# A change to a kernel

A Trainium2 kernel in raw Bass for eight cores. Each change is traced through the code before it is run; then its result is given, and at the end why.

## The inputs

From the reference program:

~~~python
kernel_name = 'mk_seq_postln_d1_jaxref_4096_18357c'
def setup_inputs(seed: int = 0):
    np.random.seed(seed)
    _w = jnp.asarray
    def _L0_attn_setup():
        import jax, jax.numpy as jnp
        import numpy as np
        NUM_HEADS = 32
        NUM_KV_HEADS = 8
        HEAD_DIM = 128
        HIDDEN = 4096
        BLOCK_SIZE = 16
        NUM_BLOCKS = 512
        BLOCKS_PER_REQ = 256
        B, S = (1, 2048)
        ROPE_BASE = 10000.0
        def _rope_cos_sin(seq_len, dim, dtype):
            inv_freq = 1.0 / ROPE_BASE ** (jnp.arange(0, dim, 2, dtype=jnp.float32) / dim)
            t = jnp.arange(seq_len, dtype=jnp.float32)
            freqs = jnp.outer(t, inv_freq)
            emb = jnp.concatenate([freqs, freqs], -1)
            return (jnp.cos(emb).astype(dtype), jnp.sin(emb).astype(dtype))
        def _rotate_half(x):
            d = x.shape[-1] // 2
            return jnp.concatenate([-x[..., d:], x[..., :d]], axis=-1)
        key = jax.random.key(seed)
        ks = jax.random.split(key, 6)
        sc = 0.02
        return {'hidden_states': jax.random.normal(ks[0], (B, S, HIDDEN), jnp.float32), 'k_cache': jax.random.normal(ks[1], (NUM_BLOCKS, NUM_KV_HEADS, BLOCK_SIZE, HEAD_DIM), jnp.float32), 'v_cache': jax.random.normal(ks[2], (NUM_BLOCKS, NUM_KV_HEADS, BLOCK_SIZE, HEAD_DIM), jnp.float32), 'Wq': jax.random.normal(ks[3], (HIDDEN, HIDDEN), jnp.float32) * sc, 'Wo': jax.random.normal(ks[4], (HIDDEN, HIDDEN), jnp.float32) * sc, 'block_table': jax.random.randint(ks[5], (BLOCKS_PER_REQ,), 0, NUM_BLOCKS, jnp.int32)}
    _L0_attn_in = _L0_attn_setup()
    def _L0_ffn_setup():
        import jax, jax.numpy as jnp
        import numpy as np
        UNITS = 4096
        INPUT_SIZE = 4096
        COMPRESSED = INPUT_SIZE * UNITS // 8
        key = jax.random.key(seed)
        k1, k2 = jax.random.split(key)
        x = jax.random.normal(k1, (2, 4096, INPUT_SIZE), dtype=jnp.float32)
        kernel = jax.random.randint(k2, (COMPRESSED,), -1, 2, dtype=jnp.int32).astype(jnp.int8)
        return {'x': x, 'kernel': kernel}
    _L0_ffn_in = _L0_ffn_setup()
    _d = {
        "L0_attn_hidden_states": _L0_attn_in["hidden_states"],
        "L0_attn_k_cache": _L0_attn_in["k_cache"],
        "L0_attn_v_cache": _L0_attn_in["v_cache"],
        "L0_attn_Wq": _L0_attn_in["Wq"],
        "L0_attn_Wo": _L0_attn_in["Wo"],
        "L0_attn_block_table": _L0_attn_in["block_table"],
        "L0_ffn_kernel": _L0_ffn_in["kernel"],
    }
    _x0 = _d["L0_attn_hidden_states"]
    _d["L0_attn_hidden_states"] = jax.random.normal(jax.random.fold_in(jax.random.key(seed), 1), (4, 4096, 4096), dtype=_x0.dtype)
    del _x0
    return _d
~~~

## The kernel

This version passes the check below. Lines that stand in the diff are not repeated here, as marked.

~~~python
import contextlib
import numpy as np
import ml_dtypes
import concourse.bass as bass
import concourse.mybir as mybir
from concourse.bass import IndirectOffsetOnAxis
from concourse.bass_utils import run_bass_kernel_spmd
F32 = mybir.dt.float32
BF16 = mybir.dt.bfloat16
I32 = mybir.dt.int32
I8 = mybir.dt.int8
AF = mybir.ActivationFunctionType
ALU = mybir.AluOpType
NCORES = 8
T = 2048
D = 4096
NH = 32
HD = 128
NKV = 8
NBLK, BS, NSEL = 512, 16, 256
HT = T // 2
NSTEP = 16
# ... lines 23 to 29 stand in the diff
EPS = 1e-5
SEQ = 4096
_NC_CACHE = None
def _host_tables(core):
    inv_freq = (np.float32(1.0) /
                np.power(np.float32(10000.0),
                         np.arange(0, HD, 2, dtype=np.float32) / np.float32(HD)))
    t = np.arange(SEQ, dtype=np.float32)
    freqs = np.outer(t, inv_freq).astype(np.float32)
    emb = np.concatenate([freqs, freqs], -1)
    cos = np.cos(emb).astype(np.float32)
    sin = np.sin(emb).astype(np.float32)
    off = (core % 2) * T
    cosT = np.ascontiguousarray(cos[off:off + T].T)
    sinT = np.ascontiguousarray(sin[off:off + T].T)
    sinT[64:] = -sinT[64:]
    return cosT.astype(ml_dtypes.bfloat16), sinT.astype(ml_dtypes.bfloat16)
def _staged_order():
    pro = ([("x", i) for i in range(4)] + [("wq", 0)] + [("x", i) for i in range(4, 8)]
           + [("wq", 1), ("k", 0), ("wq", 2)])
    heads = [[] for _ in range(64)]
    heads[0] = [("wq", 3), ("wq", 4)]
    heads[1] = [("k", 1), ("wq", 5)]
    heads[2] = [("wq", 6), ("wq", 7)]
    heads[3] = [("wq", 8), ("wq", 9)]
    for hd in range(4, 27):
        if hd % 4 == 1:
            heads[hd].append(("k", hd // 4 + 1))
            continue
        if hd % 4 == 2:
            heads[hd].append(("wq", hd + 5))
        if hd + 6 < 32:
            heads[hd].append(("wq", hd + 6))
    heads[28] = [("x", 8), ("x", 9)]
    heads[29] = [("x", 10), ("x", 11), ("x", 12)]
    heads[30] = [("x", 13), ("x", 14), ("x", 15), ("k", 8)]
    for hd in range(32, 64):
        heads[hd].append(("wo", hd - 32))
        if hd % 4 == 1 and hd // 4 + 1 < NSTEP:
            heads[hd].append(("k", hd // 4 + 1))
    return pro, heads
PRO, HEADS = _staged_order()
ITEM = {it: k for k, it in enumerate(PRO + [it for one in HEADS for it in one])}
STAGED = {}
_seen = [0, 0]
for _it, _k in ITEM.items():
    _seen[_k % 2] += 32 if _it[0] == "k" else 16
    STAGED[_it] = _seen[_k % 2]
def _moved(it):
    return 16 * (ITEM[it] // 2 + 1)
def _proj(u):
    if u >= 0 and u % NU == 1:
        u += 1
    if u < 992:
        return min(2048, 96 + 2 * (u + 1) + min(96, max(0, u - 31)))
    if u < 1024:
        return 2048 + 3 * (u - 991)
    return min(4096, 2144 + 2 * (u - 1023))
ROTATE = {}
for _u in range(UNITS):
    for _t in range(_proj(_u - 1) // 32, _proj(_u) // 32):
        ROTATE.setdefault(_u + 1, []).append(_t)
NV = 16
def _added(u):
    hd, j = divmod(u, NU)
    return NV * hd + max(1, j // 2)
def _sum_bank(hd, half):
# ... lines 97 to 116 stand in the diff
    def slot(it):
        return m.stg[ITEM[it] % 2]
    def transpose(it, out):
        e.wait_ge(m.d_stg[ITEM[it] % 2], STAGED[it])
        e.dma_start(out=out, in_=slot(it), transpose=True).then_inc(m.d_tr[ITEM[it] % 2], 16)
    def x_block(i):
        if i == 8:
            e.wait_ge(m.p_a, 64)
        o = (i % 8) * 128
        transpose(("x", i), m.xT.rearrange("p (c t) -> p c t", t=HT)[:, :, o:o + 128])
    def wq_block(n):
        if n >= 2:
            e.wait_ge(m.p_a, 2 * n - 2)
            e.wait_ge(m.d_wst[n % 2], 16 * min(n // 2, 16))
        if n < 32:
            transpose(("wq", n), m.wqT[n % 2].rearrange("p (c o) -> p c o", o=128))
        else:
            e.dma_start(out=m.wqT[n % 2], in_=m.wqTs[n - 32, :, :]).then_inc(m.d_wl[n % 2], 16)
    def wq_store(n):
        e.wait_ge(m.d_tr[ITEM["wq", n] % 2], _moved(("wq", n)))
        e.dma_start(out=m.wqTs[n, :, :], in_=m.wqT[n % 2]).then_inc(m.d_wst[n % 2], 16)
    def k_block(s):
        if s >= 2:
            e.wait_ge(m.p_s, 128 * (s - 1))
        transpose(("k", s), m.K[s % 2].rearrange("p (c q) -> p c q", q=128))
    def wo_block(i):
        if i:
            e.wait_ge(m.d_wos, 16 * i)
        transpose(("wo", i), m.wor.rearrange("p (c o) -> p c o", o=128))
    def wo_store(i):
        e.wait_ge(m.d_tr[ITEM["wo", i] % 2], _moved(("wo", i)))
        e.dma_start(out=m.woTs[i, :, :], in_=m.wor).then_inc(m.d_wos, 16)
    def cx_store(hd):
        s, h = divmod(hd, 4)
        head = (s % 8) * 4 + h
        t0 = (s // 8) * HT
        e.wait_ge(m.v_cx, hd + 1)
        e.dma_start(out=m.ctx_s[head, :, t0:t0 + HT], in_=m.ctxn[hd % 2]
                    ).then_inc(m.d_cx[hd % 2], 16)
    def tables(half):
        if half:
            e.wait_ge(m.v_ro, 64)
# ... lines 159 to 204 stand in the diff
    e.dma_start(out=m.konst[:, :], in_=m.konst_c).then_inc(m.d_const, 16)
    tables(0)
    for i in range(4):
        x_block(i)
    wq_block(0)
    for i in range(4, 8):
        x_block(i)
    wq_block(1)
    k_block(0)
    wq_store(0)
    wq_block(2)
    wq_store(1)
    wq_store(2)
    for hd in range(64):
        if hd < 28 and hd != 2:
            n = hd + 3 if hd == 0 else hd + 3 if hd == 1 else hd + 4
            wq_block(n)
            wq_store(n)
        if hd == 2:
            wq_block(5)
            wq_store(5)
        if hd in (28, 29):
            wq_block(hd + 4)
        if hd == 32:
            wq_block(34)
        if hd == 29:
            for i in range(8, 11):
                x_block(i)
            tables(1)
        if hd == 30:
            x_block(12)
            x_block(13)
        if hd:
            cx_store(hd - 1)
        if hd == 2:
            wq_block(6)
            wq_store(6)
        if hd == 29:
            x_block(11)
        if hd == 30:
            x_block(14)
            x_block(15)
        if 32 <= hd < 61:
            wq_block(hd + 3)
        if hd == 30:
            k_block(8)
        elif hd % 4 == 1 and hd // 4 + 1 < NSTEP and hd != 29:
            k_block(hd // 4 + 1)
        if hd >= 32:
            if hd > 32:
                wo_store(hd - 33)
            wo_block(hd - 32)
        if hd == 62:
            wo_load(0)
            wo_load(1)
# ... lines 260 to 291 stand in the diff
        kind, i = it
        if k >= 2:
            e.wait_ge(m.d_tr[k % 2], 16 * (k // 2))
        if kind != "k":
            src = {"x": m.x_in, "wq": m.wq_in, "wo": m.wo_in}[kind]
            e.dma_start(out=m.stg[k % 2], in_=src[i * 128:(i + 1) * 128, :]
                        ).then_inc(m.d_stg[k % 2], 16)
            return
        hk = i % NKV
        if i == 0:
            e.wait_ge(m.v_idx, 16)
        for b in range(2):
            e.indirect_dma_start(m.stg[k % 2][:, b * 2048:(b + 1) * 2048], None,
                                 m.kc_in.rearrange("b h r d -> (b h) (r d)"),
                                 IndirectOffsetOnAxis(m.idxh[:, b * 8 + hk:b * 8 + hk + 1], 0)
                                 ).then_inc(m.d_stg[k % 2], 16)
        if i >= 2:
            e.wait_ge(m.p_ctx, 128 * (i - 1))
        for b in range(2):
            e.indirect_dma_start(m.V[i % 2][:, b * 2048:(b + 1) * 2048], None,
# ... lines 312 to 326 stand in the diff
    sums_in = {6: 0, 7: 0}
    sums = 0
    def bank(b, n=512):
        return PA[:, b * 512:b * 512 + n]
    def project(k):
        a, c = divmod(k, 32)
        n, tt = divmod(a, 2)
        b = 6 + a % 2
        if c == 0:
            if tt == 0:
                if n < 32:
                    e.wait_ge(m.d_tr[ITEM["wq", n] % 2], _moved(("wq", n)))
                else:
                    e.wait_ge(m.d_wl[n % 2], 16 * ((n - 32) // 2 + 1))
            if n % 32 == 0:
                x0 = n // 4 + tt * 4
                for x in range(x0, x0 + 4):
                    e.wait_ge(m.d_tr[ITEM["x", x] % 2], _moved(("x", x)))
            if a >= 2:
                e.wait_ge(m.v_ro, a - 1)
            if sums_in[b]:
                e.wait_ge(m.a_sr, sums_in[b])
            in_bank[b] = a
        mm = e.matmul(bank(b), m.wqT[n % 2][:, c * 128:(c + 1) * 128],
                      m.xT[:, c * HT + tt * 512:c * HT + tt * 512 + 512],
                      start=(c == 0), stop=(c == 31))
        if c == 31:
            mm.then_inc(m.p_a, 1)
    def scores(u):
        s = u // 128
        hd, j = divmod(u, NU)
        if u % 128 == 0:
            e.wait_ge(m.d_tr[ITEM["k", s] % 2], _moved(("k", s)))
        if j == 0:
            e.wait_ge(m.v_q, 2 * hd + 2)
        if u >= 2:
            e.wait_ge(m.a_e, u - 1)
        kc = m.K[s % 2][:, j * 128:(j + 1) * 128]
        b = (u % 2) * 2
        q = m.qT[:, (hd % 4) * HT:(hd % 4 + 1) * HT]
        e.matmul(bank(b), kc, q[:, 0:512], start=True, stop=True)
        e.matmul(bank(b + 1), kc, q[:, 512:HT], start=True, stop=True
                 ).then_inc(m.p_s, 1)
    def context(u):
        s = u // 128
        hd, j = divmod(u, NU)
        if u % 128 == 0:
            e.wait_ge(m.d_v[s % 2], 32 * (s // 2 + 1))
        e.wait_ge(m.a_e, u + 1)
        if j == 0 and hd:
            e.wait_ge(m.a_cx, hd)
        vc = m.V[s % 2][:, j * 128:(j + 1) * 128]
        E = m.E[u % 14]
        e.matmul(bank(4), vc, E[:, 0:512], start=(j == 0), stop=(j == 31))
        e.matmul(bank(5), vc, E[:, 512:1024], start=(j == 0), stop=(j == 31)
                 ).then_inc(m.p_ctx, 1)
    def head_sums(hd, half):
        nonlocal sums
        b = _sum_bank(hd, half)
        e.wait_ge(m.v_acc, NV * (hd + 1))
        if in_bank[b] is not None:
            e.wait_ge(m.v_ro, in_bank[b] + 1)
        if sums_in[b]:
            e.wait_ge(m.a_sr, sums_in[b])
        sums += 1
        sums_in[b] = sums
# ... lines 393 to 429 stand in the diff
    e.wait_ge(m.d_const, 48)
    scores(0)
    for u in range(UNITS):
        hd, j = divmod(u, NU)
        if u + 1 < UNITS:
            scores(u + 1)
        if j == 0 and hd:
            context(u - 1)
        elif j == 2:
            context(u - 2)
            context(u - 1)
        elif j >= 3:
            context(u - 1)
        if hd and j in (9, 11):
            head_sums(hd - 1, j // 11)
        for k in range(_proj(u - 1), _proj(u)):
            project(k)
# ... lines 447 to 464 stand in the diff
        e.wait_ge(m.p_ctx, NU * (hd + 1))
        if hd:
            e.wait_ge(m.v_cx, hd)
        e.copy(m.cxf, PA[:, 2048:3072]).then_inc(m.a_cx, 1)
    def sums_row(hd, half):
        b = _sum_bank(hd, half)
        e.wait_ge(m.p_sum, 2 * hd + half + 1)
        if hd:
            e.wait_ge(m.v_cx, hd)
        e.copy(m.rcp[0:1, half * 512:(half + 1) * 512], PA[0:1, b * 512:b * 512 + 512]
               ).then_inc(m.a_sr, 1)
    def row_out(hd):
        e.wait_ge(m.a_sr, 2 * hd + 2)
        e.dma_start(out=m.sum_s[hd % 2:hd % 2 + 1, :], in_=m.rcp[0:1, :]).then_inc(m.d_r0, 16)
    def row_in(hd):
        e.wait_ge(m.d_r0, 16 * (hd + 1))
        e.dma_start(out=m.scol[:, :], in_=m.sum_s[hd % 2, :].rearrange("(p i) -> p i", i=8)
                    ).then_inc(m.d_r1, 16)
    def inverse_out(hd):
        e.wait_ge(m.v_rec, hd + 1)
        e.dma_start(out=m.inv_s[hd % 2, :].rearrange("(p i) -> p i", i=8), in_=m.rcol[:, :]
                    ).then_inc(m.d_r2, 16)
    def inverse_in(hd):
# ... lines 488 to 501 stand in the diff
        e.wait_ge(m.p_s, u + 1)
        if u >= 14:
            e.wait_ge(m.p_ctx, u - 13)
            e.wait_ge(m.v_acc, _added(u - 14))
        b = (u % 2) * 1024
        e.activation(m.E[u % 14], PA[:, b:b + 1024], AF.Exp, m.konst[:, 0:1], SCALE
                     ).then_inc(m.a_e, 1)
        if not hd:
            continue
        if j == 1:
            evacuate(hd - 1)
        if j in (10, 12):
            sums_row(hd - 1, j // 12)
        if j == 13:
            row_out(hd - 1)
        if j == 15:
            row_in(hd - 1)
        if j == 20:
            inverse_out(hd - 1)
        if j == 23:
            inverse_in(hd - 1)
    evacuate(63)
    sums_row(63, 0)
    sums_row(63, 1)
    row_out(63)
# ... lines 527 to 540 stand in the diff
    def rotate(a):
        b = 6 + a % 2
        t0 = (a % 2) * 512
        ps = PA[:, b * 512:b * 512 + 512]
        e.wait_ge(m.d_cs, 32 * (a // 64 + 1))
        e.wait_ge(m.p_a, a + 1)
        if a:
            e.wait_ge(m.v_q, a)
        e.tensor_mul(m.t1[0:64, :], ps[64:128, :], m.sin[64:128, t0:t0 + 512])
        e.tensor_mul(m.t1[64:128, :], ps[0:64, :], m.sin[0:64, t0:t0 + 512])
        e.tensor_mul(m.t2, ps, m.cos[:, t0:t0 + 512]).then_inc(m.v_ro, 1)
        n = a // 2
        o = (n % 4) * HT + t0
        if n >= 4 and t0 == 0:
            e.wait_ge(m.p_s, NU * (n - 3))
        e.wait_ge(m.v_ro, a + 1)
        e.tensor_add(m.qT[:, o:o + 512], m.t1, m.t2).then_inc(m.v_q, 1)
    def add_pair(hd, g):
        E = m.E2[(hd * 16 + g) % 7]
        e.wait_ge(m.a_e, hd * NU + 2 * g + 2)
        if g == 1:
            if hd:
                e.wait_ge(m.v_acc, NV * hd)
            e.tensor_add(m.acc2, m.E2[(hd * 16) % 7], E).then_inc(m.v_acc, 1)
        else:
            e.wait_ge(m.v_acc, NV * hd + g - 1)
            e.tensor_add(m.acc2, m.acc2, E).then_inc(m.v_acc, 1)
    def halves(hd):
        if hd:
            e.wait_ge(m.p_sum, 2 * hd)
        e.wait_ge(m.v_acc, NV * hd + NV - 1)
        e.tensor_add(m.acc, m.acc2[:, 0:1024], m.acc2[:, 1024:2048]).then_inc(m.v_acc, 1)
    def normalize(hd):
        e.wait_ge(m.a_cx, hd + 1)
        e.wait_ge(m.d_r3, 16 * (hd + 1))
        if hd >= 2:
            e.wait_ge(m.d_cx[hd % 2], 16 * (hd // 2))
        e.tensor_mul(m.ctxn[hd % 2], m.cxf, m.rcp).then_inc(m.v_cx, 1)
    def invert(hd):
        e.wait_ge(m.d_r1, 16 * (hd + 1))
        if hd:
            e.wait_ge(m.d_r2, 16 * hd)
        e.reciprocal(m.rcol[:, :], m.scol[:, :]).then_inc(m.v_rec, 1)
    def step():
# ... lines 585 to 634 stand in the diff
            e.tensor_scalar(m.idxh[:, b * 8 + hk:b * 8 + hk + 1], m.idx[:, b:b + 1], 8, hk,
                            op0=ALU.mult, op1=ALU.add).then_inc(m.v_idx, 1)
    for a in range(3):
        rotate(a)
    for u in range(UNITS):
        hd, j = divmod(u, NU)
        if j % 2 and j >= 3:
            add_pair(hd, j // 2)
        if j == 31:
# ... lines 644 to 688 stand in the diff
    def dram(name, shape, dtype, kind="Internal"):
        return nc.dram_tensor(name, shape, dtype, kind=kind).ap()
    m.x_in = dram("x_in", [T, D], F32, "ExternalInput")
    m.wq_in = dram("wq_in", [D, D], F32, "ExternalInput")
    m.wo_in = dram("wo_in", [D, D], F32, "ExternalInput")
    m.kc_in = dram("kc_in", [NBLK, NKV, BS, HD], F32, "ExternalInput")
    m.vc_in = dram("vc_in", [NBLK, NKV, BS, HD], F32, "ExternalInput")
    m.bt_in = dram("bt_in", [NSEL], I32, "ExternalInput")
    m.fk_in = dram("fk_in", [512, D], I8, "ExternalInput")
    m.cos_in = dram("cos_in", [HD, T], BF16, "ExternalInput")
    m.sin_in = dram("sin_in", [HD, T], BF16, "ExternalInput")
    m.y_out = dram("y_out", [T, D], F32, "ExternalOutput")
    m.wqTs = dram("wqT_s", [32, 128, 4096], BF16)
    m.woTs = dram("woT_s", [32, 128, 4096], BF16)
    m.ctx_s = dram("ctx_s", [NH, HD, T], BF16)
    m.sum_s = dram("sum_s", [2, HT], F32)
    m.inv_s = dram("inv_s", [2, HT], F32)
    m.ones_c = nc.inline_tensor(np.ones((128, 1), dtype=np.float32), name="ones_c").ap()
    m.konst_c = nc.inline_tensor(
        np.tile(np.array([[-CSHIFT, EPS, 0.0, 0.0]], dtype=np.float32), (128, 1)),
        name="konst_c").ap()
    base = (nc.sbuf_base + 63) // 64 * 64
    def at(name, off, cols, dtype):
        return nc.alloc_sbuf_tensor_at(name, [128, cols], dtype, offset=base + off)[:, :]
    m.xT = at("xT", 0, 32768, BF16)
    m.qT = at("qT", 65536, 4096, BF16)
    m.E2 = [at(f"E{k}", 73728 + 4096 * k if k < 6 else 176128, 2048, BF16) for k in range(7)]
    m.E = [m.E2[k // 2][:, k % 2 * 1024:(k % 2 + 1) * 1024] for k in range(14)]
    m.K = [at(f"K{k}", 98304 + 8192 * k, 4096, BF16) for k in range(2)]
    m.V = [at(f"V{k}", 114688 + 8192 * k, 4096, BF16) for k in range(2)]
    m.wqT = [at(f"wqT{k}", 131072 + 8192 * k, 4096, BF16) for k in range(2)]
    m.stg = [at(f"stg{k}", 147456 + 8192 * k, 4096, BF16) for k in range(2)]
    m.acc2 = at("acc2", 163840, 2048, F32)
    m.acc = at("acc", 172032, 1024, F32)
    m.rcp = at("rcp", 180224, 1024, F32)
    m.cxf = at("cxf", 184320, 1024, F32)
    m.ctxn = [at(f"ctxn{k}", 188416 + 2048 * k, 1024, BF16) for k in range(2)]
    m.t1 = at("ta", 192512, 512, F32)
    m.t2 = at("tb", 194560, 512, F32)
    m.cos = at("cos", 196608, 1024, BF16)
# ... lines 729 to 750 stand in the diff
        m.d_const, m.d_cs, m.d_wos, m.d_fk = s["d_const"], s["d_cs"], s["d_wos"], s["d_fk"]
        m.d_stg = [s["d_stg0"], s["d_stg1"]]
        m.d_tr = [s["d_tr0"], s["d_tr1"]]
        m.d_v = [s["d_v0"], s["d_v1"]]
        m.d_wst = [s["d_wst0"], s["d_wst1"]]
# ... lines 756 to 773 stand in the diff
                sync_program(e, m)
            @block.gpsimd
            def _(e):
                gpsimd_program(e, m)
            @block.tensor
            def _(e):
                tensor_program(e, m)
            @block.vector
            def _(e):
                vector_program(e, m)
            @block.scalar
            def _(e):
                scalar_program(e, m)
    return nc
def _get_nc():
    global _NC_CACHE
    if _NC_CACHE is None:
        _NC_CACHE = build_nc()
    return _NC_CACHE
def kernel(L0_attn_hidden_states, L0_attn_k_cache, L0_attn_v_cache,
           L0_attn_Wq, L0_attn_Wo, L0_attn_block_table, L0_ffn_kernel):
    x = np.ascontiguousarray(np.asarray(L0_attn_hidden_states, dtype=np.float32)
                             .reshape(16384, D))
    wq = np.ascontiguousarray(np.asarray(L0_attn_Wq, dtype=np.float32))
    wo = np.ascontiguousarray(np.asarray(L0_attn_Wo, dtype=np.float32))
    kc = np.ascontiguousarray(np.asarray(L0_attn_k_cache, dtype=np.float32))
    vc = np.ascontiguousarray(np.asarray(L0_attn_v_cache, dtype=np.float32))
    bt = np.ascontiguousarray(np.asarray(L0_attn_block_table, dtype=np.int32))
    fk = np.ascontiguousarray(np.asarray(L0_ffn_kernel, dtype=np.int8).reshape(512, D))
    nc = _get_nc()
    in_maps = []
    for c in range(NCORES):
        cosT, sinT = _host_tables(c)
        in_maps.append({
            "x_in": np.ascontiguousarray(x[c * T:(c + 1) * T]),
            "wq_in": wq, "wo_in": wo, "kc_in": kc, "vc_in": vc,
            "bt_in": bt, "fk_in": fk,
            "cos_in": cosT, "sin_in": sinT,
        })
    res = run_bass_kernel_spmd(nc, in_maps, core_ids=list(range(NCORES)))
    out = np.concatenate([np.asarray(r["y_out"]) for r in res.results], axis=0)
    return out.reshape(4, 4096, 4096)
if __name__ == "__main__":
    build_nc()
    print("build ok")
~~~

## The check

Each version is built for the chip and then run in the instruction-level simulator with its race detector on. The run must end, and the outputs must be finite and agree with the reference within bounds. A version can fail by a data race, a semaphore race, a deadlock, NaN or inf, wrong values, a read of memory that it has not written, or a refusal by the build. The simulator fills memory that was never written with NaN and refuses most reads of bytes that still belong to an earlier tile.

## Change 1, to the kernel above

~~~diff
--- before.py
+++ after.py
@@ -23,7 +23,6 @@
 NU = 32
 UNITS = NSTEP * 4 * NU
 NROW = T // 128
-NG = 4
 NOB = 16
 SCALE = float(np.float32(1.0) / np.float32(np.sqrt(np.float32(128.0))))
 CSHIFT = 10.0
@@ -97,20 +96,37 @@
     if hd == 63:
         return 7 - half
     return 7 - (_proj((hd + 1) * NU + (9, 11)[half] - 1) // 32) % 2
-def _std(row, second):
-    if row < 12:
-        return 2 * row + second + 1
-    return 24 + 4 * ((row - 12) // 2) + 2 * second + row % 2 + 1
+START = (0, 0, 2, 4, 16, 18, 22, 24, 32, 34, 38, 40, 48, 50, 54, 56)
+NPOS = START[-1] + NOB
+TILES = [(q, row) for q in range(NPOS) for row in range(NROW) if START[row] <= q < START[row] + NOB]
+LAST = [TILES.index((START[row] + NOB - 1, row)) for row in range(NROW)]
+PASSED = [0]
+for _q in range(NPOS):
+    PASSED.append(PASSED[-1] + sum(q == _q for q, _ in TILES))
+BEHIND = {"first": 0, "fold": 2, "ffn0": 6, "add0": 7, "ffn1": 8, "add1": 9, "second": 11}
+STAGES = {}
+_at = 0
+for _row in range(NROW):
+    _at = max(LAST[_row], _at + 6) if _row else LAST[0]
+    for _name, _d in BEHIND.items():
+        STAGES.setdefault(_at + _d, []).append((_name, _row))
+NTILE = max(STAGES) + 1
+MOMENTS = {}
+for _w in range(NTILE):
+    for _name, _row in STAGES.get(_w, ()):
+        if _name in ("first", "add1"):
+            MOMENTS[_name, _row] = len(MOMENTS) + 1
 class _Mem:
     pass
 SEMS = (
     "d_const", "d_stg0", "d_stg1", "d_tr0", "d_tr1", "d_v0", "d_v1", "d_cs",
     "d_wst0", "d_wst1", "d_wl0", "d_wl1", "d_wos", "d_wb0", "d_wb1", "d_cx0", "d_cx1",
-    "d_ct0", "d_ct1", "d_ct2", "d_ct3", "d_z0", "d_z1", "d_xs0", "d_xs1", "d_y0", "d_y1",
-    "d_fk", "d_r0", "d_r1", "d_r2", "d_r3",
+    "d_ct0", "d_ct1", "d_ct2", "d_ct3", "d_ct4", "d_z0", "d_z1", "d_z2", "d_z3", "d_z4", "d_z5",
+    "d_xs", "d_y0", "d_y1", "d_y2", "d_y3", "d_y4", "d_y5", "d_fk",
+    "d_r0", "d_r1", "d_r2", "d_r3",
     "p_a", "p_s", "p_ctx", "p_sum", "p_w", "p_f",
-    "a_e", "a_cx", "a_sr", "a_sq", "a_std",
-    "v_idx", "v_ro", "v_q", "v_acc", "v_rec", "v_cx", "v_w", "v_l", "v_p1", "v_fold", "v_f", "v_p4",
+    "a_e", "a_cx", "a_sr", "a_std",
+    "v_idx", "v_ro", "v_q", "v_acc", "v_rec", "v_cx", "v_w", "v_l", "v_mv", "v_fold", "v_f",
     "v_y",
 )
 def sync_program(e, m):
@@ -159,46 +175,33 @@
         t0 = half * HT
         e.dma_start(out=m.cos, in_=m.cos_in[:, t0:t0 + HT]).then_inc(m.d_cs, 16)
         e.dma_start(out=m.sin, in_=m.sin_in[:, t0:t0 + HT]).then_inc(m.d_cs, 16)
-    def wo_load(blk):
-        if blk < 2:
+    def wo_load(q):
+        if q < 2:
             e.wait_ge(m.p_a, 128)
         else:
-            e.wait_ge(m.p_w, 4 * (blk - 1))
-        if blk < NOB:
-            e.wait_ge(m.d_wos, 16 * (2 * blk + 2))
-        b = blk % NOB
+            e.wait_ge(m.p_w, PASSED[q - 1])
+        if q < NOB:
+            e.wait_ge(m.d_wos, 16 * (2 * q + 2))
+        b = q % NOB
         for h in range(2):
-            e.dma_start(out=m.woT[blk % 2][:, h * 4096:(h + 1) * 4096],
-                        in_=m.woTs[2 * b + h, :, :]).then_inc(m.d_wb[blk % 2], 16)
+            e.dma_start(out=m.woT[q % 2][:, h * 4096:(h + 1) * 4096],
+                        in_=m.woTs[2 * b + h, :, :]).then_inc(m.d_wb[q % 2], 16)
     def cx_load(row):
-        g, r = divmod(row, 4)
-        if g:
-            e.wait_ge(m.p_w, ((g - 1) * NOB + NOB - 1) * 4 + r + 1)
+        if row == 4:
+            e.wait_ge(m.p_s, UNITS)
+        elif row > 4:
+            e.wait_ge(m.p_w, LAST[row - 5] + 1)
         for k in range(2):
             e.wait_ge(m.d_cx[k], 16 * (16 if row < 8 else 32))
-        e.dma_start(out=m.ctxT[r].rearrange("p (h t) -> p h t", t=128),
+        e.dma_start(out=m.ctxT[row % 5].rearrange("p (h t) -> p h t", t=128),
                     in_=m.ctx_s[:, :, row * 128:(row + 1) * 128].rearrange("h d t -> d h t")
-                    ).then_inc(m.d_ct[r], 16)
-    def x_load(row):
-        if row < 2:
-            e.wait_ge(m.p_sum, 128)
-            e.wait_ge(m.v_cx, 64)
-            for k in range(2):
-                e.wait_ge(m.d_cx[k], 16 * 32)
-        else:
-            e.wait_ge(m.d_y[row % 2], 16 * (row // 2))
-        e.dma_start(out=m.z[row % 2], in_=m.x_in[row * 128:(row + 1) * 128, :]
-                    ).then_inc(m.d_z[row % 2], 16)
+                    ).then_inc(m.d_ct[row % 5], 16)
     def xs_transpose(row):
         e.wait_ge(m.v_fold, row + 1)
-        if row >= 2:
-            e.wait_ge(m.p_f, 2 * (row - 2) + 2)
-        e.dma_start(out=m.xsT[row % 2].rearrange("p (c t) -> p c t", t=128),
-                    in_=m.xsb[row % 2], transpose=True).then_inc(m.d_xs[row % 2], 16)
-    def y_store(row):
-        e.wait_ge(m.v_y, row + 1)
-        e.dma_start(out=m.y_out[row * 128:(row + 1) * 128, :], in_=m.z[row % 2]
-                    ).then_inc(m.d_y[row % 2], 16)
+        if row:
+            e.wait_ge(m.p_f, 2 * row)
+        e.dma_start(out=m.xsT.rearrange("p (c t) -> p c t", t=128), in_=m.xsb, transpose=True
+                    ).then_inc(m.d_xs, 16)
     e.dma_start(out=m.idx[:, :], in_=m.bt_in.rearrange("(b p) -> p b", p=128),
                 allow_slow_non_contiguous=True).then_inc(m.d_const, 16)
     e.dma_start(out=m.ones[:, :], in_=m.ones_c).then_inc(m.d_const, 16)
@@ -260,32 +263,19 @@
             for row in range(4):
                 cx_load(row)
     wo_store(31)
+    cx_load(4)
     cx_store(63)
-    for g in range(NG):
-        for b in range(NOB):
-            if g and b % 3 == 1 and b < 12:
-                xs_transpose((g - 1) * 4 + b // 3)
-            if g and b % 3 == 1 and 4 <= b <= 13:
-                y_store((g - 1) * 4 + b // 3 - 1)
-            if b == 14:
-                x_load(g * 4)
-            if g and b in (2, 5, 8):
-                x_load((g - 1) * 4 + b // 3 + 1)
-            if g * NOB + b + 2 < NG * NOB:
-                wo_load(g * NOB + b + 2)
-            if b == NOB - 1 and g + 1 < NG:
-                for r in range(4):
-                    cx_load((g + 1) * 4 + r)
-    for row in (12, 14):
-        if row == 14:
-            x_load(14)
-        x_load(row + 1)
-        xs_transpose(row)
-        xs_transpose(row + 1)
-        y_store(row)
-        y_store(row + 1)
-    e.wait_ge(m.d_y[0], 16 * 8)
-    e.wait_ge(m.d_y[1], 16 * 8)
+    for q in range(NPOS):
+        if q + 2 < NPOS:
+            wo_load(q + 2)
+        for row in range(NROW):
+            if START[row] + NOB == q + 1 and row + 5 < NROW:
+                cx_load(row + 5)
+            if START[row] + NOB == q:
+                xs_transpose(row)
+    for row in (14, 15):
+        if START[row] + NOB >= NPOS:
+            xs_transpose(row)
 def gpsimd_program(e, m):
     def stage(it):
         k = ITEM[it]
@@ -312,15 +302,46 @@
                                  m.vc_in.rearrange("b h r d -> (b h) (r d)"),
                                  IndirectOffsetOnAxis(m.idxh[:, b * 8 + hk:b * 8 + hk + 1], 0)
                                  ).then_inc(m.d_v[i % 2], 16)
+    def x_load(row):
+        e.dma_start(out=m.z[row % 6], in_=m.x_in[row * 128:(row + 1) * 128, :]
+                    ).then_inc(m.d_z[row % 6], 16)
+    def fw_load(c):
+        e.dma_start(out=m.fw[c], in_=m.fk_in[c * 128:(c + 1) * 128, :]).then_inc(m.d_fk, 16)
+    def y_store(row):
+        e.wait_ge(m.v_y, row + 1)
+        e.dma_start(out=m.y_out[row * 128:(row + 1) * 128, :], in_=m.z[row % 6]
+                    ).then_inc(m.d_y[row % 6], 16)
     for it in PRO:
         stage(it)
     for one in HEADS:
         for it in one:
             stage(it)
+    e.wait_ge(m.p_a, 128)
+    x_load(0)
+    for k in range(2):
+        e.wait_ge(m.d_tr[k], 16 * ((len(ITEM) + 1 - k) // 2))
+    x_load(1)
     e.wait_ge(m.p_ctx, UNITS)
-    for c in range(4):
-        e.dma_start(out=m.fw[:, c * 4096:(c + 1) * 4096],
-                    in_=m.fk_in[c * 128:(c + 1) * 128, :]).then_inc(m.d_fk, 16)
+    e.wait_ge(m.v_acc, NV * 64)
+    x_load(2)
+    e.wait_ge(m.p_sum, 128)
+    x_load(3)
+    for c in range(3):
+        fw_load(c)
+    x_load(5)
+    e.wait_ge(m.d_wos, 16 * 32)
+    fw_load(3)
+    e.wait_ge(m.v_cx, 64)
+    for k in range(2):
+        e.wait_ge(m.d_cx[k], 16 * 32)
+    x_load(4)
+    for row in range(NROW):
+        y_store(row)
+        if row + 6 < NROW:
+            e.wait_ge(m.d_y[row % 6], 16 * (row // 6 + 1))
+            x_load(row + 6)
+    for k in range(6):
+        e.wait_ge(m.d_y[k], 16 * ((NROW + 5 - k) // 6))
 def tensor_program(e, m):
     PA = m.PA
     in_bank = {6: None, 7: None}
@@ -393,37 +414,35 @@
         o = half * 512
         e.matmul(bank(b)[0:1, :], m.ones[:, 0:1], m.acc[:, o:o + 512], start=True, stop=True
                  ).then_inc(m.p_sum, 1)
-    def out_tile(g, b, r):
-        w = (g * NOB + b) * 4 + r
-        blk = g * NOB + b
+    def out_tile(w):
+        q, row = TILES[w]
         if w == 0:
             e.wait_ge(m.a_e, UNITS)
-        if r == 0:
-            e.wait_ge(m.d_wb[blk % 2], 32 * (blk // 2 + 1))
-        if b == 0:
-            e.wait_ge(m.d_ct[r], 16 * (g + 1))
+        if w == PASSED[q]:
+            e.wait_ge(m.d_wb[q % 2], 32 * (q // 2 + 1))
+        if q == START[row]:
+            e.wait_ge(m.d_ct[row % 5], 16 * (row // 5 + 1))
         if w >= 4:
             e.wait_ge(m.v_w, w - 3)
-        wo = m.woT[blk % 2].rearrange("p (h c o) -> p c h o", h=2, o=128)
+        wo = m.woT[q % 2].rearrange("p (h c o) -> p c h o", h=2, o=128)
         for c in range(NH):
-            mm = e.matmul(bank(w % 4, 256), m.ctxT[r][:, c * 128:(c + 1) * 128], wo[:, c, :, :],
-                          start=(c == 0), stop=(c == NH - 1))
+            mm = e.matmul(bank(w % 4, 256), m.ctxT[row % 5][:, c * 128:(c + 1) * 128],
+                          wo[:, c, :, :], start=(c == 0), stop=(c == NH - 1))
         mm.then_inc(m.p_w, 1)
     def ffn(row, half):
         if half == 0:
-            e.wait_ge(m.d_xs[row % 2], 16 * (row // 2 + 1))
+            e.wait_ge(m.d_xs, 16 * (row + 1))
             if row == 0:
                 e.wait_ge(m.d_fk, 64)
                 e.wait_ge(m.a_cx, 64)
                 e.wait_ge(m.a_sr, 128)
         if row or half:
             e.wait_ge(m.v_f, 2 * row + half)
-        xs = m.xsT[row % 2]
         for ic in range(4):
             for nn in range(4):
-                o = ic * 4096 + half * 2048 + nn * 512
-                mm = e.matmul(bank(4 + nn), xs[:, ic * 128:(ic + 1) * 128], m.fw[:, o:o + 512],
-                              start=(ic == 0), stop=(ic == 3))
+                o = half * 2048 + nn * 512
+                mm = e.matmul(bank(4 + nn), m.xsT[:, ic * 128:(ic + 1) * 128],
+                              m.fw[ic][:, o:o + 512], start=(ic == 0), stop=(ic == 3))
         mm.then_inc(m.p_f, 1)
     for k in range(_proj(-1)):
         project(k)
@@ -447,18 +466,14 @@
     context(UNITS - 1)
     head_sums(63, 0)
     head_sums(63, 1)
-    for g in range(NG):
-        for b in range(NOB):
-            for r in range(4):
-                out_tile(g, b, r)
-                if g and b % 3 == 2 and b <= 11 and r == 1:
-                    ffn((g - 1) * 4 + b // 3, 0)
-                if g and b % 3 == 0 and 3 <= b <= 12 and r == 0:
-                    ffn((g - 1) * 4 + b // 3 - 1, 1)
-    for row in (12, 14):
-        for k in range(2):
-            ffn(row + k, 0)
-            ffn(row + k, 1)
+    for w in range(NTILE):
+        if w < len(TILES):
+            out_tile(w)
+        for name, row in STAGES.get(w, ()):
+            if name == "ffn0":
+                ffn(row, 0)
+            elif name == "ffn1":
+                ffn(row, 1)
 def scalar_program(e, m):
     PA = m.PA
     def evacuate(hd):
@@ -488,14 +503,10 @@
         e.wait_ge(m.d_r2, 16 * (hd + 1))
         e.dma_start(out=m.rcp, in_=m.inv_s[hd % 2, :].partition_broadcast(128)
                     ).then_inc(m.d_r3, 16)
-    def deviation(row, second):
-        st = m.stat[row % 2]
-        e.wait_ge(m.v_p4 if second else m.v_p1, row + 1)
-        e.activation(m.attnb[row % 8], m.z[row % 2], AF.Square, st[:, 2:3], 1.0,
-                     accum_out=st[:, 3:4]).then_inc(m.a_sq, 1)
-        e.wait_ge(m.a_sq, _std(row, second))
-        e.activation(st[:, 4:5], st[:, 3:4], AF.Sqrt, m.konst[:, 1:2], 1.0 / D
-                     ).then_inc(m.a_std, 1)
+    def deviation(k, row):
+        mv = m.mv[row % 2]
+        e.wait_ge(m.v_mv, k)
+        e.activation(mv[:, 2:3], mv[:, 1:2], AF.Sqrt, m.konst[:, 1:2], 1.0).then_inc(m.a_std, 1)
     e.wait_ge(m.d_const, 48)
     for u in range(UNITS):
         hd, j = divmod(u, NU)
@@ -527,14 +538,8 @@
     row_in(63)
     inverse_out(63)
     inverse_in(63)
-    for row in range(12):
-        deviation(row, 0)
-        deviation(row, 1)
-    for row in (12, 14):
-        deviation(row, 0)
-        deviation(row + 1, 0)
-        deviation(row, 1)
-        deviation(row + 1, 1)
+    for (_, row), k in MOMENTS.items():
+        deviation(k, row)
 def vector_program(e, m):
     PA = m.PA
     steps = 0
@@ -585,50 +590,46 @@
         nonlocal steps
         steps += 1
         return steps
-    def out_tile(g, b, r):
-        w = (g * NOB + b) * 4 + r
-        row = g * 4 + r
+    def out_tile(w):
+        q, row = TILES[w]
+        z = m.z[row % 6][:, q % NOB * 256:(q % NOB + 1) * 256]
         e.wait_ge(m.p_w, w + 1)
-        if b == 0 and row >= 8:
-            e.wait_ge(m.a_std, _std(row - 8, 1))
-        e.tensor_copy(m.attnb[row % 8][:, b * 256:(b + 1) * 256],
-                      PA[:, (w % 4) * 512:(w % 4) * 512 + 256]).then_inc(m.v_w, 1)
-    def add_rows(row):
-        st, z = m.stat[row % 2], m.z[row % 2]
-        e.wait_ge(m.d_z[row % 2], 16 * (row // 2 + 1))
-        e.wait_ge(m.v_w, ((row // 4) * NOB + NOB - 1) * 4 + row % 4 + 1)
-        e.scalar_tensor_tensor(z, z, 1.0, m.attnb[row % 8], ALU.mult, ALU.add,
-                               accum_out=st[:, 0:1]).then_inc(m.v_l, 1)
+        if q == START[row]:
+            e.wait_ge(m.d_z[row % 6], 16 * (row // 6 + 1))
+        e.tensor_add(z, PA[:, (w % 4) * 512:(w % 4) * 512 + 256], z).then_inc(m.v_w, 1)
+    def moments(row, c0, c1):
+        z, bn = m.z[row % 6], m.bn[row % 2]
+        for c in range(c0, c1):
+            e.bn_stats(bn[:, 6 * c:6 * c + 6], z[:, c * 512:(c + 1) * 512]).then_inc(m.v_l, 1)
+            step()
+    def together(row):
+        e.wait_ge(m.v_l, steps)
+        e.bn_aggr(m.mv[row % 2][:, 0:2], m.bn[row % 2][:, :]).then_inc(m.v_mv, 1)
+    def scale_row(row, name, sem):
+        mv, z = m.mv[row % 2], m.z[row % 6]
+        e.wait_ge(m.a_std, MOMENTS[name, row])
+        e.reciprocal(mv[:, 3:4], mv[:, 2:3]).then_inc(m.v_l, 1)
         e.wait_ge(m.v_l, step())
-        e.tensor_scalar_mul(st[:, 2:3], st[:, 0:1], -1.0 / D).then_inc(m.v_p1, 1)
-    def scale_rows(row, second, sem):
-        st, z = m.stat[row % 2], m.z[row % 2]
-        e.wait_ge(m.a_std, _std(row, second))
-        e.reciprocal(st[:, 5:6], st[:, 4:5]).then_inc(m.v_l, 1)
-        e.wait_ge(m.v_l, step())
-        e.tensor_scalar(z, z, st[:, 2:3], st[:, 5:6], op0=ALU.add, op1=ALU.mult
+        e.tensor_scalar(z, z, mv[:, 0:1], mv[:, 3:4], op0=ALU.subtract, op1=ALU.mult
                         ).then_inc(sem, 1)
     def fold(row):
-        z = m.z[row % 2]
-        scale_rows(row, 0, m.v_l)
+        z = m.z[row % 6]
+        scale_row(row, "first", m.v_l)
         e.wait_ge(m.v_l, step())
-        e.tensor_add(m.f1, z[:, 0:2048], z[:, 2048:4096]).then_inc(m.v_l, 1)
+        e.tensor_add(m.f1, z[:, 0:1024], z[:, 1024:2048]).then_inc(m.v_l, 1)
+        for o in (2048, 3072):
+            e.wait_ge(m.v_l, step())
+            e.tensor_add(m.f1, m.f1, z[:, o:o + 1024]).then_inc(m.v_l, 1)
         e.wait_ge(m.v_l, step())
-        e.tensor_add(m.f1[:, 0:1024], m.f1[:, 0:1024], m.f1[:, 1024:2048]).then_inc(m.v_l, 1)
-        e.wait_ge(m.v_l, step())
-        if row >= 2:
-            e.wait_ge(m.d_xs[row % 2], 16 * (row // 2))
-        e.tensor_add(m.xsb[row % 2], m.f1[:, 0:512], m.f1[:, 512:1024]).then_inc(m.v_fold, 1)
+        if row:
+            e.wait_ge(m.d_xs, 16 * row)
+        e.tensor_add(m.xsb, m.f1[:, 0:512], m.f1[:, 512:1024]).then_inc(m.v_fold, 1)
     def add_ffn(row, half):
-        st, z = m.stat[row % 2], m.z[row % 2]
-        zh = z[:, half * 2048:(half + 1) * 2048]
+        zh = m.z[row % 6][:, half * 2048:(half + 1) * 2048]
         e.wait_ge(m.p_f, 2 * row + half + 1)
-        e.scalar_tensor_tensor(zh, zh, 1.0, PA[:, 2048:4096], ALU.mult, ALU.add,
-                               accum_out=st[:, half:half + 1]).then_inc(m.v_f, 1)
-        if half:
-            e.wait_ge(m.v_f, 2 * row + 2)
-            e.tensor_scalar(st[:, 2:3], st[:, 0:1], st[:, 1:2], -1.0 / D, op0=ALU.add,
-                            op1=ALU.mult).then_inc(m.v_p4, 1)
+        e.tensor_add(zh, PA[:, 2048:4096], zh).then_inc(m.v_f, 1)
+        e.wait_ge(m.v_f, 2 * row + half + 1)
+        moments(row, 4 * half, 4 * half + 4)
     e.wait_ge(m.d_const, 48)
     for b in range(2):
         for hk in range(NKV):
@@ -644,45 +645,29 @@
             halves(hd)
         for a in ROTATE.get(u, ()):
             rotate(a)
-        if hd and j == 17:
+        if hd and j == 13:
             invert(hd - 1)
         if hd and j == 25:
             normalize(hd - 1)
     invert(63)
     normalize(63)
-    for g in range(NG):
-        for b in range(NOB):
-            for r in range(4):
-                if g == 0 and b == 0 and r == 0:
-                    e.wait_ge(m.v_acc, NV * 64)
-                if g == 1 and b == 0 and r == 0:
-                    for k in range(2):
-                        e.wait_ge(m.d_tr[k], 16 * ((len(ITEM) + 1 - k) // 2))
-                out_tile(g, b, r)
-                if not g:
-                    continue
-                row = (g - 1) * 4 + b // 3
-                if b % 3 == 1 and r == 0 and 4 <= b <= 13:
-                    scale_rows(row - 1, 1, m.v_y)
-                if b % 3 == 0 and r == 1 and 3 <= b <= 12:
-                    add_ffn(row - 1, 1)
-                if b % 3 == 0 and r == 1 and b <= 9:
-                    add_rows(row)
-                if b % 3 == 1 and r == 0 and b <= 10:
-                    fold(row)
-                if b % 3 == 2 and r == 2 and b <= 11:
-                    add_ffn(row, 0)
-    for row in (12, 14):
-        add_rows(row)
-        add_rows(row + 1)
-        fold(row)
-        fold(row + 1)
-        add_ffn(row, 0)
-        add_ffn(row, 1)
-        add_ffn(row + 1, 0)
-        add_ffn(row + 1, 1)
-        scale_rows(row, 1, m.v_y)
-        scale_rows(row + 1, 1, m.v_y)
+    for w in range(NTILE):
+        if w < len(TILES):
+            out_tile(w)
+        for name, row in STAGES.get(w, ()):
+            if name == "first":
+                e.wait_ge(m.v_w, LAST[row] + 1)
+                moments(row, 0, 8)
+                together(row)
+            elif name == "fold":
+                fold(row)
+            elif name == "add0":
+                add_ffn(row, 0)
+            elif name == "add1":
+                add_ffn(row, 1)
+                together(row)
+            elif name == "second":
+                scale_row(row, "add1", m.v_y)
 def build_nc():
     nc = bass.Bass("TRN2", target_bir_lowering=False)
     m = _Mem()
@@ -729,22 +714,23 @@
     m.sin = at("sin", 198656, 1024, BF16)
     m.wor = at("wor", 200704, 4096, BF16)
     m.woT = [at(f"woT{k}", 16384 * k, 8192, BF16) for k in range(2)]
-    m.ctxT = [at(f"ctxT{k}", 32768 + 8192 * k, 4096, BF16) for k in range(4)]
-    m.fw = at("fw", 98304, 16384, BF16)
-    m.attnb = [at(f"attnb{k}", (65536 if k < 4 else 98304) + 8192 * k, 4096, BF16)
-               for k in range(8)]
-    m.z = [at(f"z{k}", 163840 + 16384 * k, 4096, F32) for k in range(2)]
-    m.f1 = at("fold", 196608, 2048, F32)
-    m.xsb = [at(f"xsb{k}", 204800 + 1024 * k, 512, BF16) for k in range(2)]
-    m.xsT = [at(f"xsT{k}", 206848 + 1024 * k, 512, BF16) for k in range(2)]
-    m.idx = nc.alloc_sbuf_tensor_at("idx", [128, 2], I32, offset=base + 208896)
-    m.idxh = nc.alloc_sbuf_tensor_at("idxh", [128, 16], I32, offset=base + 208960)
-    m.ones = nc.alloc_sbuf_tensor_at("ones", [128, 1], F32, offset=base + 209024)
-    m.konst = nc.alloc_sbuf_tensor_at("konst", [128, 4], F32, offset=base + 209088)
-    m.scol = nc.alloc_sbuf_tensor_at("scol", [128, 8], F32, offset=base + 209152)
-    m.rcol = nc.alloc_sbuf_tensor_at("rcol", [128, 8], F32, offset=base + 209184)
-    m.stat = [nc.alloc_sbuf_tensor_at(f"stat{k}", [128, 8], F32, offset=base + 209216 + 32 * k)
-              for k in range(2)]
+    m.ctxT = [at(f"ctxT{k}", 32768 + 8192 * k, 4096, BF16) for k in range(5)]
+    m.z = [at(f"z{k}", o, 4096, F32)
+           for k, o in enumerate((131072, 147456, 73728, 163840, 180224, 90112))]
+    m.fw = [at(f"fw{k}", o, 4096, BF16) for k, o in enumerate((106496, 114688, 122880, 196608))]
+    m.f1 = at("fold", 204800, 1024, F32)
+    m.xsb = at("xsb", 208896, 512, BF16)
+    m.xsT = at("xsT", 209920, 512, BF16)
+    m.idx = nc.alloc_sbuf_tensor_at("idx", [128, 2], I32, offset=base + 210944)
+    m.idxh = nc.alloc_sbuf_tensor_at("idxh", [128, 16], I32, offset=base + 211008)
+    m.ones = nc.alloc_sbuf_tensor_at("ones", [128, 1], F32, offset=base + 211072)
+    m.konst = nc.alloc_sbuf_tensor_at("konst", [128, 4], F32, offset=base + 211136)
+    m.scol = nc.alloc_sbuf_tensor_at("scol", [128, 8], F32, offset=base + 211200)
+    m.rcol = nc.alloc_sbuf_tensor_at("rcol", [128, 8], F32, offset=base + 211232)
+    m.mv = [nc.alloc_sbuf_tensor_at(f"mv{k}", [128, 8], F32, offset=base + 211264 + 32 * k)
+            for k in range(2)]
+    m.bn = [nc.alloc_sbuf_tensor_at(f"bn{k}", [128, 48], F32, offset=base + 211328 + 192 * k)
+            for k in range(2)]
     m.PA = nc.alloc_psum_tensor("PA", [128, 4096], F32)
     with contextlib.ExitStack() as es:
         s = {name: es.enter_context(nc.semaphore(name)) for name in SEMS}
@@ -756,18 +742,17 @@
         m.d_wl = [s["d_wl0"], s["d_wl1"]]
         m.d_wb = [s["d_wb0"], s["d_wb1"]]
         m.d_cx = [s["d_cx0"], s["d_cx1"]]
-        m.d_ct = [s["d_ct0"], s["d_ct1"], s["d_ct2"], s["d_ct3"]]
-        m.d_z = [s["d_z0"], s["d_z1"]]
-        m.d_xs = [s["d_xs0"], s["d_xs1"]]
-        m.d_y = [s["d_y0"], s["d_y1"]]
+        m.d_ct = [s["d_ct0"], s["d_ct1"], s["d_ct2"], s["d_ct3"], s["d_ct4"]]
+        m.d_z = [s["d_z0"], s["d_z1"], s["d_z2"], s["d_z3"], s["d_z4"], s["d_z5"]]
+        m.d_y = [s["d_y0"], s["d_y1"], s["d_y2"], s["d_y3"], s["d_y4"], s["d_y5"]]
+        m.d_xs = s["d_xs"]
+        m.d_r0, m.d_r1, m.d_r2, m.d_r3 = s["d_r0"], s["d_r1"], s["d_r2"], s["d_r3"]
         m.p_a, m.p_s, m.p_ctx = s["p_a"], s["p_s"], s["p_ctx"]
         m.p_sum, m.p_w, m.p_f = s["p_sum"], s["p_w"], s["p_f"]
-        m.a_e, m.a_cx, m.a_sq, m.a_std = s["a_e"], s["a_cx"], s["a_sq"], s["a_std"]
-        m.v_idx, m.v_ro, m.v_acc = s["v_idx"], s["v_ro"], s["v_acc"]
-        m.v_rec, m.v_w, m.v_l, m.v_p1 = s["v_rec"], s["v_w"], s["v_l"], s["v_p1"]
-        m.v_fold, m.v_f, m.v_p4, m.v_y = s["v_fold"], s["v_f"], s["v_p4"], s["v_y"]
-        m.v_q, m.v_cx, m.a_sr = s["v_q"], s["v_cx"], s["a_sr"]
-        m.d_r0, m.d_r1, m.d_r2, m.d_r3 = s["d_r0"], s["d_r1"], s["d_r2"], s["d_r3"]
+        m.a_e, m.a_cx, m.a_sr, m.a_std = s["a_e"], s["a_cx"], s["a_sr"], s["a_std"]
+        m.v_idx, m.v_ro, m.v_q, m.v_acc = s["v_idx"], s["v_ro"], s["v_q"], s["v_acc"]
+        m.v_rec, m.v_cx, m.v_w, m.v_l = s["v_rec"], s["v_cx"], s["v_w"], s["v_l"]
+        m.v_mv, m.v_fold, m.v_f, m.v_y = s["v_mv"], s["v_fold"], s["v_f"], s["v_y"]
         with nc.Block() as block:
             @block.sync
             def _(e):
~~~

### Trace

1. Hunks in order.
- Constants: `NG` goes. `START`, `TILES`, `LAST`, `PASSED`, `BEHIND`, `STAGES` and `MOMENTS` arrive, and the semaphore list changes.
- Sync: `wo_load`, `cx_load` (five slots) and `xs_transpose` (one xsT) are rewritten, `cx_load(4)` is added, and the tail becomes a loop over positions q.
- GpSimd: x loads, fw loads and y stores move here.
- Tensor: `out_tile(w)` takes its tile from TILES, and ffn follows STAGES.
- Scalar: `deviation` becomes only a Sqrt on `mv`.
- Vector: the tile is added straight into z, moments use bn_stats/bn_aggr, fold works in 1024 columns, and `invert` moves from j 17 to 13.
- Layout: six z, four fw, one f1/xsb/xsT, plus mv and bn.

2. Space. The last tensor ends at 211328 + 384 = 211712 plus base. The Trainium skill's SBUF page leaves 224 - 16 KiB = 212992 bytes usable. That leaves 1280 bytes. The value of `nc.sbuf_base` is not printed, but nothing here shows an overflow.

3. Which old bytes does each new buffer cover?
- z0 (131072) covers wqT0/1; `e.wait_ge(m.p_a, 128)` closes it, since loads of blocks 62 and 63 waited for all the stores.
- z1 covers stg; the `d_tr` totals close it.
- z2 and z5 cover E0..E5 and K0; `p_ctx` at UNITS and `v_acc` at 1024 come first.
- z3 covers acc2, acc and E6; `p_sum` 128 precedes x_load(3).
- z4 covers rcp, cxf, ctxn, t1 and t2; `v_cx` 64 and both `d_cx` at 512 precede it.
- fw3 covers cos, sin and half of wor; `d_wos` 512 covers wor, and `p_ctx` implies every rotate is done.
- ctxT4 at 65536 is qT; `e.wait_ge(m.p_s, UNITS)` closes it.
- f1 covers the other half of wor; the fold follows tiles of position 15, whose wo_load waited for `d_wos` 512.

4. Operands. int8 to BF16 `fw_load` is a casting DMA, which the DMA page allows only from GpSimd, and it is issued there. `tensor_add(z, PA, z)` has one PSUM input. Both fit.

5. `invert` at j 13. It waits for `d_r1`, which scalar issues at j 15 (row_in). Can scalar get there while vector is blocked? At j = 15 its activation needs `_added(u - 14)`, j = 1, giving 16*hd + 1, which is add_pair g = 1 at vector j = 3. The sums at j 9 and 11 need `v_acc` from the previous head. Projection runs at most about four matmuls a unit and waits for the rotation two groups back, so a gap of three units is covered.

6. Tables by hand.
- Positions 0,1 hold 2 tiles; 2,3 hold 3; 4..15 hold 4. So PASSED[16] = 58.
- Position 16 holds rows 2,3,4: PASSED[17] = 61. Then 64, 67, 70, 72, 74, 77, 80 for [18]..[24].
- Positions 24..31 hold rows 4,5,6,7: PASSED[31] = 108, PASSED[32] = 112.
- Position 32 holds rows 5 (18..33), 6 (22..37), 7 (24..39) and 8 (starts 32): four tiles, PASSED[33] = 116.
- LAST = 54, 55, 61, 67, 108, 116, 132, 140, ...
- `_at` = 54, 60, 66, 72, then max(108, 78) = 108.

7. Sync against tensor, row 0. Sync at q = 16 first runs `wo_load(18)`, whose wait is `PASSED[17]` = 61, and only then `xs_transpose(0)`. Tensor issues `ffn(0, 0)` after out_tile(54 + 6 = 60), so 61 tiles have been issued. 61 meets 61 exactly, with no slack.

8. Rows 1 to 3.
- Row 1 is in the same iteration. It needs `p_f` 2, from ffn1(0) after tile 62. Tile 62 is at position 17, already loaded.
- Row 2, q = 18: wo_load(20) needs 67, and ffn0(2) comes after tile 72, i.e. 73 tiles. `p_f` 4 comes after tile 68, at position 19, loaded.
- Row 3, q = 20: wo_load(22) needs 72 against 79. ffn1(2) is after tile 74, position 22, just loaded; its ctxT slot was filled by cx_load(6) at q = 15.
These rows go through.

9. Row 4. START[4] + 16 = 32, so `xs_transpose(4)` stands in iteration q = 32, after `if q + 2 < NPOS: wo_load(q + 2)`. That is wo_load(34), with `e.wait_ge(m.p_w, PASSED[q - 1])` = PASSED[33] = 116. ffn0(4) is at stage 108 + 6 = 114. Tensor runs out_tile(114), the 115th tile, and then `ffn(4, 0)`, which blocks on `e.wait_ge(m.d_xs, 16 * (row + 1))` = 80.

10. Can anything else release either side? `p_w` is incremented only by out_tile, once per tile, so it stays at 115. `d_xs` is incremented only by xs_transpose, which sync issues in order; it stays at 64. Tile 115, (32, 8), comes behind the blocked ffn on tensor. Could row 4's transpose be issued in an earlier iteration? Its condition is `START[row] + NOB == q`, only q = 32, and the tail loop covers rows 14 and 15 alone. The cycle closes on every schedule: sync needs tile 115, tensor needs the transpose, and the transpose is behind sync's wait. The difference from row 0 is that position 16 has three tiles and position 32 has four.

11. Does an earlier hazard arrive first?
- z reuse: y_store(0) needs second(0) at stage 65; row 6 needs z0 from tile 76. Row 8 needs z2 at tile 115, with second(2) at 77.
- mv0/bn0: row 2 starts at stage 66, after second(0) at 65; `a_std` orders the scalar read before the next bn_aggr.
- xsb: fold(row) waits for `d_xs` 16*row. xsT: transpose waits for `p_f` 2*row.
- `v_l`: fold makes five increments with five steps, and bn_stats adds one step each, so the counts agree.
- ctxT: slot 0 for row 5 waits for LAST[0] + 1 = 55, and `d_ct[0]` 32 is awaited at START.
- Banks 4..7: ffn of row 0 waits for `a_cx` 64 and `a_sr` 128; later ones wait for `v_f`.
None is open.

12. Weighing. The printed waits show no race before tile 115. The forecast is that the run stops in the output phase: tensor after tile 114 in ffn of row 4, sync in wo_load(34), with vector, scalar and GpSimd starved behind them. This is certain on any timing.

Verdict before the run: it deadlocks (chance of passing: 3 in 100).

### Result

The version deadlocked.

~~~text
DeadlockException: Deadlock detected!
simulate(): machine quiescent with 5 timeline(s) still parked — deadlock:
  Core 0: PE waits for SP, SP waits for PE.
  Core 0: PE is stuck at I-22855 (EventSemaphore, just before kernel.py:444): d_xs (Sem128) is 64 and must be >= 80. SP I-932 (DmaTransposeAnt, kernel.py:203) would add 16, but comes 5 instructions after I-927, where SP is stuck; 11 more instructions would add to it.
  Core 0: SP is stuck at I-927 (EventSemaphore, just before kernel.py:187): p_w (Sem144) is 115 and must be >= 116. PE I-22906 (Matmult, kernel.py:429) would add 1, but comes 51 instructions after I-22855, where PE is stuck; 140 more instructions would add to it.
  Core 0: DVE is stuck at I-33029 (EventSemaphore, just before kernel.py:599): p_w (Sem144) is 115 and must be >= 116. PE I-22906 (Matmult, kernel.py:429) would add 1, but comes 51 instructions after I-22855, where PE is stuck; 140 more instructions would add to it.
  Core 0: ACT is stuck at I-43093 (EventSemaphore, just before kernel.py:509): v_mv (Sem158) is 9 and must be >= 10. DVE I-33051 (BNStatsAggregate, kernel.py:607) would add 1, but comes 22 instructions after I-33029, where DVE is stuck; 22 more instructions would add to it.
  Core 0: PL is stuck at I-1456 (EventSemaphore, just before kernel.py:312): v_y (Sem161) is 4 and must be >= 5. DVE I-33083 (TensorScalarPtr, kernel.py:613) would add 1, but comes 54 instructions after I-33029, where DVE is stuck; 11 more instructions would add to it.
~~~

## Trying a fix

Steps 9 and 10 found this: PE, at `d_xs` 64 of 80, holds tile 115, while SP, at `p_w` 115 of 116, holds `xs_transpose(4)`; DVE, ACT and PL starve. Rows 5 to 11 repeat it. Row 3's transpose must follow `wo_load(22)`, so its place has to come from the fold's tile.

~~~diff
--- before.py
+++ after.py
@@ -106,7 +106,9 @@
 BEHIND = {"first": 0, "fold": 2, "ffn0": 6, "add0": 7, "ffn1": 8, "add1": 9, "second": 11}
 STAGES = {}
+TURN = []
 _at = 0
 for _row in range(NROW):
     _at = max(LAST[_row], _at + 6) if _row else LAST[0]
+    TURN.append(max(q for q in range(NPOS) if PASSED[q] <= _at + BEHIND["fold"]))
     for _name, _d in BEHIND.items():
         STAGES.setdefault(_at + _d, []).append((_name, _row))
@@ -272,9 +274,6 @@
             if START[row] + NOB == q + 1 and row + 5 < NROW:
                 cx_load(row + 5)
-            if START[row] + NOB == q:
+            if TURN[row] == q + 1:
                 xs_transpose(row)
-    for row in (14, 15):
-        if START[row] + NOB >= NPOS:
-            xs_transpose(row)
 def gpsimd_program(e, m):
     def stage(it):
~~~

`TURN` is 15, 17, 19, 22, 31 for rows 0 to 4. Row 4's transpose moves to q = 30, behind `wo_load(32)`; its fold needs tile 110 at position 31, already loaded. Row 3 follows `wo_load(23)`, which needs 74 tiles. Rows 14 and 15 fall at q = 69 and 70, so each row is issued once. The `v_fold` and `p_f` waits still guard both buffers. The risk left is a fault in rows 4 to 15, which never finished, or the values. Chance of passing: 87 in 100.

The patched version passed the check.

The pass confirms the forecast: rows 4 to 15 ran, and no second fault was hidden. The patched version was not run on a chip. The patch cures the cycle. It gives up some freedom of the sync stream: `wo_load(17)` and `cx_load(5)`, which wait for 58 and 55 tiles, now stand behind row 0's transpose, whose fold follows tile 56. For rows 4 to 11, one position later, after `wo_load(q + 2)` at `START[row] + NOB == q + 1`, would also serve. With the old place kept for the other rows, the place therefore did not have to come from the fold's tile.

## Why change 1 failed

An engine's stream cannot pass its own unmet wait. So a handoff must stand after the last load that its producer needs, and before the first load that needs more tiles than the consumer has run when it blocks. The kernel before the change had the `xs_transpose` of rows 0 to 11 ahead of `wo_load` within an iteration, and those of rows 12 to 15 after every `wo_load`. The Trainium skill's page on debugging hangs names unsatisfiable semaphore waits as a cause, so a chip would hang too (not run).

The trace in hindsight. The forecast was right, and steps 9 and 10 decided it. Recounted, `PASSED`, `LAST` and the stages of rows 0 to 4 hold.

Three details are false, all harmless to the finding. One is in step 1: the fw loads do not move to GpSimd, since they were issued there before the change; only the x loads and y stores move. Another is in step 5, "at most about four matmuls a unit". The skip at `u % NU == 1` gives six on the ramps, for example `_proj(33) - _proj(32)` = 169 - 163. So that closure of the moved `invert` was loosely argued; the run reaching the output phase settles the doubt. The third is in step 8: tile 74 is (22, 4), so its ctxT slot is slot 4, filled by the `cx_load(4)` before the loop; `cx_load(6)` at q = 15 serves row 6, whose first tile is 76. Tile 74 can run all the same.

Step 2 left `nc.sbuf_base` open; the program was built and simulated, which settles the space. Step 11 named no second fault, and the pass of the patched version agrees.

To carry over. When a table-driven schedule places one engine's work by tile and another's by position, compare, for every row, the count awaited by the load placed before a handoff with the count reached where the consumer blocks; the first rows can clear by zero and a later one miss by one.
